# A change to a kernel

A Trainium2 kernel in raw Bass. Each change is traced through the code before it is run; then its result is given, and at the end why.

## The inputs

From the reference program:

~~~python
kernel_name = 'mk_seq_preln_d1_jaxref_r8_09df77'
_drawn_inputs = setup_inputs
def setup_inputs(seed: int=0):
    np.random.seed(seed)
    _w = jnp.asarray
    def _L0_attn_setup():
        import jax, jax.numpy as jnp
        import numpy as np
        HIDDEN = 512
        HEADS = 32
        D_K = HIDDEN // HEADS
        key = jax.random.key(seed)
        ks = jax.random.split(key, 5)
        scale = 1.0 / np.sqrt(HIDDEN)
        x = jax.random.normal(ks[0], (2, 256, HIDDEN), dtype=jnp.float32)
        w_q = jax.random.uniform(ks[1], (HIDDEN, HIDDEN), jnp.float32, -scale, scale)
        w_k = jax.random.uniform(ks[2], (HIDDEN, HIDDEN), jnp.float32, -scale, scale)
        w_v = jax.random.uniform(ks[3], (HIDDEN, HIDDEN), jnp.float32, -scale, scale)
        w_o = jax.random.uniform(ks[4], (HIDDEN, HIDDEN), jnp.float32, -scale, scale)
        return {'x': x, 'w_q': w_q, 'w_k': w_k, 'w_v': w_v, 'w_o': w_o}
    _L0_attn_in = _L0_attn_setup()
    def _L0_ffn_setup():
        import jax, jax.numpy as jnp
        import numpy as np
        import math
        SQRT7 = math.sqrt(7.0)
        EPS = 1e-05
        def int4_quant(x):
            beta = jnp.mean(jnp.abs(x), axis=-1, keepdims=True)
            x_q = jnp.clip(jnp.round(x * SQRT7 / (beta + EPS)), -8, 7)
            return x_q * (beta * SQRT7) / SQRT7
        def int8_quant(x):
            gamma = jnp.max(jnp.abs(x), axis=-1, keepdims=True)
            x_q = jnp.clip(jnp.round(x * 127.0 / (gamma + EPS)), -128, 127)
            return x_q * gamma / 127.0
        def bitlinear(x, w, scale):
            w_mean = jnp.mean(jnp.abs(w))
            w_q = jnp.clip(jnp.round(w / (w_mean + EPS)), -1.0, 1.0)
            w_eff = w_q * w_mean * scale
            return jnp.einsum('...i,oi->...o', x, w_eff)
        key = jax.random.key(seed)
        ks = jax.random.split(key, 4)
        H, I = (512, 1376)
        B, S = (2, 256)
        x = jax.random.normal(ks[0], (B, S, H), dtype=jnp.float32)
        w_gate = jax.random.uniform(ks[1], (I, H), jnp.float32, -1.0, 1.0) / np.sqrt(H)
        w_up = jax.random.uniform(ks[2], (I, H), jnp.float32, -1.0, 1.0) / np.sqrt(H)
        w_down = jax.random.uniform(ks[3], (H, I), jnp.float32, -1.0, 1.0) / np.sqrt(I)
        ones = jnp.ones((1,), jnp.float32)
        return {'x': x, 'w_gate': w_gate, 'w_up': w_up, 'w_down': w_down, 's_gate': ones, 's_up': ones, 's_down': ones}
    _L0_ffn_in = _L0_ffn_setup()
    _d = {'L0_attn_x': _L0_attn_in['x'], 'L0_attn_w_q': _L0_attn_in['w_q'], 'L0_attn_w_k': _L0_attn_in['w_k'], 'L0_attn_w_v': _L0_attn_in['w_v'], 'L0_attn_w_o': _L0_attn_in['w_o'], 'L0_ffn_w_gate': _L0_ffn_in['w_gate'], 'L0_ffn_w_up': _L0_ffn_in['w_up'], 'L0_ffn_w_down': _L0_ffn_in['w_down'], 'L0_ffn_s_gate': _L0_ffn_in['s_gate'], 'L0_ffn_s_up': _L0_ffn_in['s_up'], 'L0_ffn_s_down': _L0_ffn_in['s_down']}
    _x0 = _d['L0_attn_x']
    _d['L0_attn_x'] = jax.random.normal(jax.random.fold_in(jax.random.key(seed), 1), (2, 1024, 512), dtype=_x0.dtype)
    del _x0
    return _d
def setup_inputs(seed=0):
    import zlib
    import numpy as np
    out = dict(_drawn_inputs(seed))
    spreads = {}
    factors = {}
    for name, (base, spread) in spreads.items():
        noise = np.random.default_rng([zlib.crc32(name.encode()), seed]).standard_normal(out[name].shape)
        drawn = base * np.exp(spread * noise) if base else spread * noise
        out[name] = jnp.asarray(drawn.astype(out[name].dtype))
    for name, factor in factors.items():
        out[name] = (out[name] * factor).astype(out[name].dtype)
    return out
~~~

## The kernel

This version passes the check below. Parts that the changes do not touch are left out, as marked.

~~~python
from contextlib import ExitStack
import numpy as np
import concourse.bass as bass
from concourse import mybir
ALU = mybir.AluOpType
ACT = mybir.ActivationFunctionType
AX = mybir.AxisListType
F32 = mybir.dt.float32
BF16 = mybir.dt.bfloat16
FP16 = mybir.dt.float16
I32 = mybir.dt.int32
I16 = mybir.dt.int16
P = 128
BATCH, SEQ, HID = 2, 1024, 512
HEADS, DK = 32, 16
INTER = 1376
# ... lines 17 to 19 left out
MAGIC = 12582912.0
INT_BIAS = 16384.0
MAGIC16 = MAGIC + INT_BIAS
# ... lines 23 to 25 left out
KT = HID // P
# ... lines 27 to 29 left out
GH = 4
HALF = 512
# ... lines 32 to 39 left out
AUX_HIGH, AUX_LOW = 32768.0, 8.0
HALF_RANGE = 32768.0
EXPONENT = 0x7F800000
IT = (INTER + P - 1) // P
ILAST = INTER - (IT - 1) * P
MEAN_BANK = 7
LATE = 2
ROWS_AT = 2
UNIT_TILES = 4 * KEYT + 1
WEIGHT_LOADS = (13, 18, 23)
WEIGHT_SUMS = (14, 19, 24)
WEIGHT_MEANS = (16, 21, 26)
WEIGHT_ROUNDS = (17, 22, 27)
JOBS = 4 * SUPERS
UNITS = 4 * SUPERS
UNIT_ITEMS = 32
SUP_ITEMS = 4 * UNIT_ITEMS
JOBS_AHEAD = 6
S_BANKS, T_BANK, T_BANKS, AV_BANK, JOB_BANK = 3, 3, 3, 6, 7
X_SCALE = 1024.0
W_SCALE = 16.0
CHAIN = (1, 0, 2)
NORM_BANK = (7, 6, 3)
CHUNKS = ((0, 512), (512, 512), (1024, INTER - 1024))
NCH = len(CHUNKS)
WCOL = KT * INTER
DCOL = IT * HID
XRING = 8
TAIL = 16
def build(nc, x, wqT, wkT, wvT, woT, wgT, wuT, wdT, s_gate, s_up, s_down, out):
    ctx = ExitStack()
    with ctx:
        def sb(name, shape, dt):
            return ctx.enter_context(nc.sbuf_tensor(name, shape, dt))
        def sem(name):
            return ctx.enter_context(nc.semaphore(name))
        parts_d = nc.dram_tensor("parts_d", [SUPERS, 2, SH, 2, DK, SEQ], FP16, kind="Internal").ap()
        att_d = nc.dram_tensor("att_d", [BATCH, 2 * DK, SH, SPB, SEQ], F32, kind="Internal").ap()
        rden_d = nc.dram_tensor("rden_d", [BATCH, SH, SPB, SEQ], F32, kind="Internal").ap()
        XV = sb("XV", [P, 4, 4096], F32)
        QK = sb("QK", [P, 2, PAIRS, 2, SEQ], FP16)
        PB = sb("PB", [P, 3, GH, HALF], F32)
        spl = sb("spl", [P, 2, 3, HALF], FP16)
        qk32 = sb("qk32", [P, 2, HALF], F32)
        Vg = sb("Vg", [P, 2, KEYT, GH, 32], F32)
# ... lines 85 to 93 stand in the diff
        ones = sb("ones", [P, P], F32)
        expo = sb("expo", [P, 4], F32)
        bst = sb("bst", [P, 4, 6], F32)
        bag = sb("bag", [P, 4, 2], F32)
        vpe = sb("vpe", [P, 4], F32)
        rstd = sb("rstd", [P, 4], F32)
        mx = sb("mx", [P, 2, 16, 2], F32)
        nm = sb("nm", [P, 2, 16], F32)
        nmr = sb("nmr", [P, 2, 16], F32)
        nmb = sb("nmb", [P, 4, 2, 2, 2], FP16)
        nmT = sb("nmT", [2 * GH, 2, HALF], FP16)
        sqsum = sb("sqsum", [P, 3], F32)
        sqtot = sb("sqtot", [P, 3], F32)
        rnorm = sb("rnorm", [P, 3], F32)
        qkscale = sb("qkscale", [P, 3], F32)
        wscale = sb("wscale", [P, 3], F32)
        vback = sb("vback", [P, 2], F32)
        expscale = sb("expscale", [P, 3], F32)
        wsum = sb("wsum", [P, 3, 4], F32)
        wtot = sb("wtot", [P, 3], F32)
        wmean = sb("wmean", [P, 3], F32)
        wrec = sb("wrec", [P, 3], F32)
        wfac = sb("wfac", [P, 3], F32)
        gu = sb("gu", [P, 3], F32)
        srow = sb("srow", [1, 3], F32)
        scal = sb("scal", [P, 3], F32)
# ... lines 120 to 125 stand in the diff
        hmx = sb("hmx", [P, 2, 4], F32)
        hm = sb("hm", [P, 2, 4], F32)
        fbag = sb("fbag", [P, TILES, 2], F32)
        frstd = sb("frstd", [P, TILES], F32)
        def xin(t):
            if t < 4:
                return PB[:, 0, t]
            if t < BT:
                return XV[:, 3, (t - 4) * HID:(t - 3) * HID]
            return XV[:, 2, (t - BT) * HID:(t - BT + 1) * HID]
        xnr = PB[:, 1]
        tern = [tg[:, :, :].rearrange("p k n -> p (k n)"), tu[:, :, :].rearrange("p k n -> p (k n)"),
                td[:, :, :].rearrange("p k n -> p (k n)")]
        QUARTERS = (INTER, INTER, DCOL // 4)
        DQ = DCOL // 4
        def raw(w, q):
            n = QUARTERS[w]
            return XV[:, (0, 3)[q // 2], q % 2 * n:(q % 2 + 1) * n]
        def ternq(w, q):
            n = (WCOL, WCOL, DCOL)[w] // 4
            return tern[w][:, q * n:(q + 1) * n]
        num = [XV[:, 1, :].rearrange("p (g t) -> p g t", g=SPB), XV[:, 2, :].rearrange("p (g t) -> p g t", g=SPB)]
        rdn = QK[:, :, :, :, :].rearrange("p s q h t -> p (s q h t)").bitcast(F32).rearrange(
            "p (b g t) -> p b g t", b=BATCH, g=SPB)
        den = qk32[:, :, 0:256]
        xh = XV[:, 0, 0:1024].rearrange("p (s n) -> p s n", s=2)
        att = XV[:, 0, 1024:2048].rearrange("p (s g t) -> p s g t", s=2, g=SPB)
        junk = XV[:, 0, 2048:2560]
        hin = XV[:, 3, 0:2 * INTER].rearrange("p (s n) -> p s n", s=2)
        rel = XV[:, 3, 2 * INTER:2 * INTER + 1024].rearrange("p (s n) -> p s n", s=2)
        xr = wqk[:, :, :, :, :].rearrange("p a b k n -> p (a b k n)").bitcast(F32).rearrange("p (t n) -> p t n", t=XRING)
        outt = PB[:, 1, 0:2]
# ... lines 158 to 165 stand in the diff
        wv = PB[:, 2].rearrange("p h n -> p (h n)").bitcast(FP16).rearrange("p (a k n) -> p a k n", a=2, k=KT)
        wpart = [wqk[:, 0], wqk[:, 1], wv]
        xparts = [XV[:, b, :].bitcast(FP16).rearrange("p (a k t) -> p a k t", a=2, k=KT) for b in range(BATCH)]
        crow = OS[0:1, :, :].bitcast(FP16).rearrange("p r n -> p (r n)").rearrange("p (r n) -> p r n", r=2)
        ps = ctx.enter_context(nc.psum_tensor("ps", [P, 8, 512], F32))
        x_in = [sem(f"x_in{r}") for r in range(TILES)]
        s_in, wo_in = sem("s_in"), sem("wo_in")
        raw_in = [[sem(f"raw_in{w}_{h}") for h in range(2)] for w in range(3)]
        consts, ident_ok, id_zero = sem("consts"), sem("ident_ok"), sem("id_zero")
        bn_step, stats, var_ok, rs_ready = sem("bn_step"), sem("stats"), sem("var_ok"), sem("rs_ready")
# ... lines 176 to 182 stand in the diff
        k_stack, q_stack = sem("k_stack"), [sem(f"q_stack{h}") for h in range(2)]
        aux_set, aux_in = sem("aux_set"), sem("aux_in")
        wn_in, wn_sum, wn_psum, wn_tot = [sem(f"wn_in{w}") for w in range(3)], sem("wn_sum"), sem("wn_psum"), sem("wn_tot")
        wn_pow, wn_step, wn_scale, es_ready = sem("wn_pow"), sem("wn_step"), sem("wn_scale"), sem("es_ready")
        w_high, w_low, xl_ready, v_back = sem("w_high"), sem("w_low"), sem("xl_ready"), sem("v_back")
        vg_ready, vg_ones = sem("vg_ready"), sem("vg_ones")
        s_psum, s_used = sem("s_psum"), sem("s_used")
        nm_ready, nm_step, nm_parts = sem("nm_ready"), sem("nm_step"), sem("nm_parts")
        rows_psum, rows_used = sem("rows_psum"), sem("rows_used")
        nm_in = [sem(f"nm_in{r}") for r in range(2)]
        st_psum, probs, av_done = sem("st_psum"), sem("probs"), sem("av_done")
        os_copy, os_out = sem("os_copy"), [sem(f"os_out{r}") for r in range(2)]
        den_in = [sem(f"den_in{b}") for b in range(2)]
        num_in = [sem(f"num_in{b}") for b in range(2)]
        rdn_in = [sem(f"rdn_in{b}") for b in range(2)]
        den_rec, rden_out = sem("den_rec"), sem("rden_out")
        xr_in = [sem(f"xr_in{r}") for r in range(XRING)]
        att_ready, o_psum, x2_ready, f_stats = sem("att_ready"), sem("o_psum"), sem("x2_ready"), sem("f_stats")
        f_bn, f_var, f_rs, xh_ready, x_abs = sem("f_bn"), sem("f_var"), sem("f_rs"), sem("xh_ready"), sem("x_abs")
        q_step, xq_ready, xq_psum, xq_copy = sem("q_step"), sem("xq_ready"), sem("xq_psum"), sem("xq_copy")
        g_psum, u_psum, rel_ready, sq_ready = sem("g_psum"), sem("u_psum"), sem("rel_ready"), sem("sq_ready")
        h_ready, hm_step, hs_ready, y_ready = sem("h_ready"), sem("hm_step"), sem("hs_ready"), sem("y_ready")
        hmx_ready, hw_ready, agu_ready, gu_step, magic_set = (sem("hmx_ready"), sem("hw_ready"), sem("agu_ready"),
                                                              sem("gu_step"), sem("magic_set"))
        qt_psum, qt_copy, d_psum, o_ready = sem("qt_psum"), sem("qt_copy"), sem("d_psum"), sem("o_ready")
        out_done = [sem(f"out_done{r}") for r in range(4)]
        scal_ok, down_zero, waits_carried = sem("scal_ok"), sem("down_zero"), sem("waits_carried")
        block = ctx.enter_context(nc.Block())
        def own_wait(eng, semaphore, value):
            eng.wait_ge(semaphore, value)
            eng.sem_inc(waits_carried, 1)
        def first(n, limit):
            return isinstance(n, int) and n < limit
        def step_items(step):
            found = []
            for j in range(4):
                n = (step + AHEAD) * 4 + j
                found.append((n // SUP_ITEMS, n % SUP_ITEMS // UNIT_ITEMS, n % UNIT_ITEMS))
            return found
        def item_at(sup, unit, k):
            return sup * SUP_ITEMS + unit * UNIT_ITEMS + k
        def item_of(k):
            return k // 8, k // 4 % 2, 1 - k % 2, k // 2 % 2
        def tile_place(at, r, i):
            return UNIT_TILES * at + 4 * r + i + (1 if r > ROWS_AT else 0)
# ... lines 228 to 242 left out
        def pe_tile_transpose(pe, t):
# ... lines 244 to 250 left out
            for k in range(KT):
# ... lines 252 to 254 left out
        def pe_tile_values(pe, t, k):
# ... lines 256 to 264 left out
            for m, (a, b) in enumerate(PRODUCTS):
                last = nc.tensor.matmul(ps[:, 4 + t % 2, :], xparts[t // BT][:, a, k, t % BT * P:(t % BT + 1) * P],
                                        wv[:, b, k, :], start=(k == 0 and m == 0), stop=(k == KT - 1 and m == 2))
            if k == KT - 1:
# ... lines 269 to 278 left out
        def pe_job(pe, n, m):
# ... lines 280 to 296 left out
            last = nc.tensor.matmul(ps[:, job_bank(n), :], wqk[:, qk, a, k, group * P:(group + 1) * P],
                                    xparts[sup // SPB][:, b, k, half * HALF:(half + 1) * HALF],
                                    start=(m == 0), stop=(m == 3 * KT - 1))
            if m == 3 * KT - 1:
# ... lines 301 to 330 left out
        def pe_max_rows(pe, unit):
# ... lines 332 to 337 left out
            dst = ps[0:2 * GH, rows_bank(unit), :].bitcast(FP16)
# ... lines 339 to 358 left out
        def pe_av(pe, sup, step):
# ... lines 360 to 362 left out
            if kt == 0:
                if unit % 2 == 0:
                    pe.wait_ge(vg_ready, sup * 2 + (set_ + 1))
                if at > 0:
                    pe.wait_ge(os_copy, at)
            for h in range(GH):
                last = nc.tensor.matmul(ps[32 * h:32 * h + 32, AV_BANK, :], Vg[:, set_, kt, h, :],
                                        PB[:, (sup * STEPS + step) % 3, h, :], start=(kt == 0), stop=(kt == KEYT - 1))
# ... lines 371 to 502 left out
        def pe_xq_transpose(pe, t):
# ... lines 504 to 507 left out
            for k in range(KT):
                last = nc.tensor.transpose(dst[:, k * P:(k + 1) * P], xh16[:, t % 2, k * P:(k + 1) * P], identb[:])
            last.then_inc(xq_psum, 1)
        def pe_gate_up(pe, t, c):
# ... lines 512 to 514 left out
            for w, bank, done, used in ((tg, 2, g_psum, rel_ready), (tu, 4, u_psum, h_ready)):
                if n >= 2:
                    pe.wait_ge(used, n - 1)
                for k in range(KT):
                    last = nc.tensor.matmul(ps[:, bank + n % 2, 0:width], xqT[:, t % 2, k, :],
                                            w[:, k, at:at + width], start=(k == 0), stop=(k == KT - 1))
                last.then_inc(done, 1)
        def pe_inner_transpose(pe, t):
# ... lines 523 to 525 left out
            for k in (8, 9, 10, 0, 1, 2, 3, 4, 5, 6, 7):
                n = P if k < IT - 1 else ILAST
# ... lines 528 to 532 left out
        def pe_down(pe, t):
# ... lines 534 to 536 left out
            for k in range(IT):
                n = P if k < IT - 1 else ILAST
                last = nc.tensor.matmul(ps[:, 7, :], qiT[0:n, t % 2, k, :], td[0:n, k, :],
                                        start=(k == 0), stop=(k == IT - 1))
# ... lines 541 to 544 left out
        def _(pe):
# ... lines 546 to 555 left out
            for n in range(JOBS_AHEAD):
                for m in range(3 * KT):
# ... lines 558 to 571 left out
            for t in range(TILES):
# ... lines 573 to 575 left out
                for k in range(KT):
# ... lines 577 to 587 left out
            for w in range(3):
                pe.wait_ge(w_tern[w], 4)
# ... lines 590 to 592 left out
                if tile_at(p):
                    pe_gate_up(pe, p, 0)
                    pe_gate_up(pe, p, 1)
                if tile_at(p - 1):
                    pe_inner_transpose(pe, p - 1)
                if tile_at(p):
                    pe_gate_up(pe, p, 2)
                if tile_at(p + 1):
                    pe_xq_transpose(pe, p + 1)
                if p + 2 >= BT and tile_at(p + 2):
                    pe_attention_out(pe, p + 2)
                if tile_at(p - 1):
                    pe_down(pe, p - 1)
        def act_tile_copy(act, t):
            b = t // BT
            act.wait_ge(xt_psum, t + 1)
            nc.scalar.activation(xparts[b][:, 0, :, t % BT * P:(t % BT + 1) * P],
                                 ps[:, tile_bank(t), :].rearrange("p (k t) -> p k t", k=KT), ACT.Copy, scale=X_SCALE)\
                .then_inc(xt_copy, 1)
        def act_value_copy(act, t):
            act.wait_ge(v_psum, t + 1)
            if t == 0:
                act.wait_ge(v_back, 1)
            nc.scalar.activation(XV[:, 3 - t // BT, t % BT * HID:(t % BT + 1) * HID], ps[:, 4 + t % 2, :], ACT.Copy,
                                 scale=vback[:, 1:2])\
                .then_inc(v_copy, 1)
        def act_job(act, n):
            act.wait_ge(job_psum, n + 1)
            if n >= 2:
                act.wait_ge(job_split, n - 1)
            nc.scalar.activation(qk32[:, n % 2, :], ps[:, job_bank(n), :], ACT.Copy,
                                 scale=1.0 / (X_SCALE * W_SCALE)).then_inc(job_copy, 1)
        def act_squares(act, w):
            act.wait_ge(wn_in[w], 16)
            nc.scalar.activation(wpart[w][:, 0].bitcast(BF16), wraw[w], ACT.Square, accum_out=sqsum[:, w:w + 1])\
                .then_inc(wn_sum, 1)
        def act_weights(act, w, c, n):
            act.wait_ge(wn_scale, CHAIN.index(w) + 1)
            act.wait_ge(wn_sum, CHAIN.index(w) + 1)
            nc.scalar.activation(wpart[w][:, 0, :, c:c + n], wraw[w][:, :, c:c + n], ACT.Copy, scale=wscale[:, w:w + 1])\
                .then_inc(w_high, 1)
        def act_abs(act, w, q):
            act.wait_ge(raw_in[w][q // 2], 48 if (w, q // 2) == (2, 1) else 32)
            if w > 0 and q == 0:
                act.wait_ge(w_low, 5)
# ... lines 638 to 643 stand in the diff
            at = sup * STEPS + step
            act.wait_ge(st_psum, n + 1)
            if i == 0 and at >= 3:
                act.wait_ge(av_done, at - 2)
            nc.scalar.activation(PB[:, at % 3, i, :], ps[:, tile_bank_of(tile_place(sup * 4 + step // KEYT, step % KEYT, i)), :],
                                 ACT.Exp, scale=exp_reg).then_inc(probs, 1)
        def act_sums(act, at):
            act.wait_ge(av_done, KEYT * (at + 1))
            act.wait_ge(os_out[at % 2], 16 * (at // 2 + 1))
            nc.scalar.activation(OS[:, at % 2, :], ps[:, AV_BANK, :], ACT.Copy).then_inc(os_copy, 1)
        def act_rows(act, at):
            act.wait_ge(rows_psum, at + 1)
            act.wait_ge(nm_in[at % 2], 32 * (at // 2 + 1))
            nc.scalar.activation(nmT[:, at % 2, :], ps[0:2 * GH, rows_bank(at), :].bitcast(FP16)[:, 0:HALF],
                                 ACT.Copy).then_inc(rows_used, 1)
        def act_superunit(act, sup, last):
            for step in range(STEPS):
                at, r = sup * 4 + step // KEYT, step % KEYT
                if r == 3 and at + 1 < UNITS:
                    act_rows(act, at + 1)
                act_exp(act, sup, step, 0)
                if r == 0 and job_in(at - 1):
                    act_job(act, job_in(at - 1))
                act_exp(act, sup, step, 1)
                act_exp(act, sup, step, 2)
                act_exp(act, sup, step, 3)
                if r == 1 and at > 0:
                    act_sums(act, at - 1)
                if r in (4, 6):
# ... lines 673 to 678 stand in the diff
                act_sums(act, UNITS - 1)
        def act_abs_x(act, t):
            act.wait_ge(xh_ready, t + 1)
            if t >= 4:
                act.wait_ge(xq_ready, t - 3)
            if t >= 1:
                act.wait_ge(x_abs, t)
            nc.scalar.activation(junk, xh[:, t % 2, :], ACT.Abs, scale=1.0 / HID,
                                 accum_out=bsum[:, t % 4:t % 4 + 1]).then_inc(x_abs, 1)
        def act_xq_copy(act, t):
            act.wait_ge(xq_psum, t + 1)
            if t >= 2:
                act.wait_ge(u_psum, (t - 1) * NCH)
            nc.scalar.activation(xqT[:, t % 2].rearrange("p k t -> p (k t)"), ps[:, 1, :].bitcast(I16)[:, 0:HID],
                                 ACT.Copy, bias=-INT_BIAS).then_inc(xq_copy, 1)
        def act_gate(act, t, c):
            n, width = t * NCH + c, CHUNKS[c][1]
            act.wait_ge(g_psum, n + 1)
            if n >= 2:
                act.wait_ge(h_ready, n - 1)
            nc.scalar.activation(rel[:, n % 2, 0:width], ps[:, 2 + n % 2, 0:width], ACT.Relu,
                                 scale=agu[:, t % 2, 0:1]).then_inc(rel_ready, 1)
            act.wait_ge(rel_ready, n + 1)
            nc.scalar.activation(rel[:, n % 2, 0:width], rel[:, n % 2, 0:width], ACT.Square).then_inc(sq_ready, 1)
        def act_inner_round(act, t):
            act.wait_ge(hs_ready, t + 1)
            nc.scalar.activation(hin[:, t % 2, :], hin[:, t % 2, :], ACT.Identity, bias=magic16[:],
                                 scale=hm[:, t % 2, 2:3]).then_inc(y_ready, 1)
        def act_inner_copy(act, t):
            act.wait_ge(qt_psum, t * 2 + 1)
            if t >= 2:
                act.wait_ge(d_psum, t - 1)
            src = ps[:, 1, :].bitcast(I16)
            nc.scalar.activation(qiT[:, t % 2, 8:10, :].rearrange("p k t -> p (k t)"), src[:, 4 * P:6 * P],
                                 ACT.Copy, bias=-INT_BIAS)
            nc.scalar.activation(qiT[0:ILAST, t % 2, 10, :], src[0:ILAST, 6 * P:7 * P],
                                 ACT.Copy, bias=-INT_BIAS).then_inc(qt_copy, 1)
            act.wait_ge(qt_psum, t * 2 + 2)
            nc.scalar.activation(qiT[:, t % 2, 0:8, :].rearrange("p k t -> p (k t)"), ps[:, 6, :].bitcast(I16),
                                 ACT.Copy, bias=-INT_BIAS).then_inc(qt_copy, 1)
        @block.scalar
        def _(act):
            act_squares(act, 1)
            act_tile_copy(act, 0)
            act_tile_copy(act, 1)
            act_squares(act, 0)
            act_tile_copy(act, 2)
            act_tile_copy(act, 3)
            act_weights(act, 1, 0, 256)
            act_tile_copy(act, 4)
            act_tile_copy(act, 5)
            act_weights(act, 0, 0, 256)
            act_tile_copy(act, 6)
            act_tile_copy(act, 7)
            act_squares(act, 2)
            act_job(act, 0)
            act_job(act, 1)
            act_weights(act, 2, 0, HID)
            act_job(act, 2)
            act_job(act, 3)
            act_weights(act, 1, 256, 256)
            act_job(act, 4)
            act_job(act, 5)
            act_weights(act, 0, 256, 256)
            for t in range(TILES):
                if t in EARLY_TRANSPOSES:
                    for n in range(2):
                        act_tile_copy(act, EARLY_TRANSPOSES[t] + n)
                act_value_copy(act, t)
                if t == 11:
                    act_rows(act, 0)
            act.wait_ge(es_ready, 1)
            act.reg_load(exp_reg, expscale[0:1, 2:3].bitcast(I32))
            for sup in range(SUPERS):
# ... lines 753 to 759 stand in the diff
                act_gate(act, p, 1)
                if tile_at(p - 1):
                    act_inner_copy(act, p - 1)
                act_gate(act, p, 2)
                if tile_at(p + 1):
                    act_xq_copy(act, p + 1)
                act_inner_round(act, p)
                if tile_at(p + 2):
                    act_abs_x(act, p + 2)
            act_inner_copy(act, TILES - 1)
        def dve_bn(dve, t):
            dve.wait_ge(x_in[t], 16)
            if t >= 4:
                dve.wait_ge(stats, t // 4)
            nc.vector.bn_stats(bst[:, t % 4, :], xin(t)).then_inc(bn_step, 1)
        def dve_stats(dve, j):
            dve.wait_ge(bn_step, j * 4 + 4)
            if j > 0:
                dve.wait_ge(xn_ready, j * 4)
            for r in range(4):
                last = nc.vector.bn_aggr(bag[:, r, :], bst[:, r, :])
            last.then_inc(stats, 1)
        def dve_normalise(dve, t):
            if t % 4 == 0:
                dve.wait_ge(stats, t // 4 + 1)
                dve.wait_ge(rs_ready, t // 4 + 1)
            if t >= 4:
                dve.wait_ge(xt_psum, t - 3)
            nc.vector.tensor_scalar(xnr[:, t % 4, :], xin(t), bag[:, t % 4, 0:1], rstd[:, t % 4:t % 4 + 1],
                                    ALU.subtract, ALU.mult).then_inc(xn_ready, 1)
        def dve_tiles(dve, j):
            for r in range(4):
                dve_bn(dve, j * 4 + r)
            dve_stats(dve, j)
            for r in range(4):
                dve_normalise(dve, j * 4 + r)
        def dve_total(dve, w):
            dve.wait_ge(w_abs, 4 * w + 4)
            nc.vector.reduce_sum(wtot[:, w:w + 1], wsum[:, w, :], AX.X).then_inc(w_tot, 1)
        def dve_factor(dve, w):
            dve.wait_ge(w_psum, w + 1)
            nc.vector.tensor_scalar(wmean[:, w:w + 1], ps[:, MEAN_BANK, 8 * w:8 * w + 1], 1.0 / (INTER * HID), None, ALU.mult)\
                .then_inc(w_step, 1)
            dve.wait_ge(w_step, 3 * w + 1)
            nc.vector.tensor_scalar(wrec[:, w:w + 1], wmean[:, w:w + 1], Q_EPS, None, ALU.add).then_inc(w_step, 1)
            nc.vector.tensor_tensor(wfac[:, w:w + 1], scal[:, w:w + 1], wmean[:, w:w + 1], ALU.mult)\
# ... lines 806 to 812 left out
        def dve_scales(dve, w):
# ... lines 814 to 816 left out
            nc.vector.tensor_scalar(own, rnorm[:, w:w + 1], HALF_RANGE / float(np.sqrt(HID)), None, ALU.mult)\
# ... lines 818 to 821 left out
            nc.vector.tensor_scalar(wscale[:, w:w + 1], own, W_SCALE, None, ALU.mult).then_inc(wn_scale, 1)
        def dve_exp_scale(dve):
            nc.vector.tensor_tensor(expscale[:, 0:1], qkscale[:, 0:1], qkscale[:, 1:2], ALU.mult).then_inc(wn_step, 1)
# ... lines 825 to 827 left out
            nc.vector.tensor_scalar(expscale[:, 2:3], expscale[:, 1:2], 1.0 / float(np.sqrt(DK)), None, ALU.mult)\
                .then_inc(es_ready, 1)
        def dve_v_back(dve):
            dve.wait_ge(wn_scale, 3)
            nc.vector.tensor_scalar(vback[:, 0:1], wscale[:, 2:3], X_SCALE, None, ALU.mult).then_inc(wn_step, 1)
            dve.wait_ge(wn_step, 9)
            nc.vector.reciprocal(vback[:, 1:2], vback[:, 0:1]).then_inc(v_back, 1)
        def dve_weights(dve, w, c, n, order):
            dve.wait_ge(w_high, order)
            nc.vector.scalar_tensor_tensor(out=wpart[w][:, 1, :, c:c + n], in0=wraw[w][:, :, c:c + n], scalar=wscale[:, w:w + 1],
                                           in1=wpart[w][:, 0, :, c:c + n], op0=ALU.mult, op1=ALU.subtract).then_inc(w_low, 1)
        def dve_tile_rest(dve, t):
            dve.wait_ge(xt_copy, t + 1)
            high = xparts[t // BT][:, 0, :, t % BT * P:(t % BT + 1) * P]
            nc.vector.scalar_tensor_tensor(out=xparts[t // BT][:, 1, :, t % BT * P:(t % BT + 1) * P],
                                           in0=ps[:, tile_bank(t), :].rearrange("p (k t) -> p k t", k=KT), scalar=X_SCALE,
                                           in1=high, op0=ALU.mult, op1=ALU.subtract).then_inc(xl_ready, 1)
# ... lines 845 to 873 left out
        def dve_tail(dve):
            nc.vector.tensor_scalar(wfd[:], wfac[:, 2:3], 1.0 / 127.0, None, ALU.mult).then_inc(scal_ok, 1)
            dve.wait_ge(scal_ok, 2)
            nc.vector.tensor_copy(gu[:, 0:2], wfac[:, 0:2]).then_inc(gu_step, 1)
            nc.vector.tensor_scalar(gu[:, 2:3], wfac[:, 1:2], -1.0, None, ALU.mult).then_inc(gu_step, 1)
# ... lines 879 to 881 left out
            for t in range(BT):
                dve_x2(dve, t)
                if t == 1:
                    for w in range(3):
                        dve.wait_ge(w_tern[w], 4)
# ... lines 887 to 902 left out
        def dve_centre(dve, t):
# ... lines 904 to 906 left out
            nc.vector.tensor_scalar(xh[:, t % 2, :], xr[:, t % XRING, :], fbag[:, t, 0:1], None, ALU.subtract).then_inc(xh_ready, 1)
        def dve_quant(dve, t):
# ... lines 909 to 912 left out
            nc.vector.tensor_scalar(bq[:, s, 0:1], mean, frstd[:, t:t + 1], Q_EPS, ALU.mult, ALU.add).then_inc(q_step, 1)
# ... lines 914 to 916 left out
            nc.vector.tensor_scalar(agu[:, s, :], gu[:], mean, frstd[:, t:t + 1], ALU.mult, ALU.mult).then_inc(agu_ready, 1)
# ... lines 918 to 920 left out
            nc.vector.tensor_scalar(bq[:, s, 2:3], bq[:, s, 1:2], frstd[:, t:t + 1], SQRT7, ALU.mult, ALU.mult)\
                .then_inc(q_step, 1)
            dve.wait_ge(q_step, n + 3)
            nc.vector.tensor_scalar(xh[:, s, :], xh[:, s, :], bq[:, s, 2:3], MAGIC16, ALU.mult, ALU.add).then_inc(q_step, 1)
# ... lines 925 to 927 left out
        def dve_inner(dve, t, c):
# ... lines 929 to 934 left out
            nc.vector.tensor_tensor(chunk, ps[:, 4 + n % 2, 0:width], rel[:, n % 2, 0:width], ALU.mult).then_inc(h_ready, 1)
# ... lines 936 to 938 left out
        def dve_inner_scale(dve, t):
# ... lines 940 to 947 left out
            nc.vector.tensor_scalar(h[:, 0:1], top, agu[:, s, 2:3], Q_EPS, ALU.mult, ALU.add).then_inc(hm_step, 1)
            nc.vector.tensor_scalar(h[:, 3:4], top, agu[:, s, 2:3], wfd[:, 0:1], ALU.mult, ALU.mult).then_inc(hw_ready, 1)
# ... lines 950 to 952 left out
            nc.vector.tensor_scalar(h[:, 2:3], h[:, 1:2], agu[:, s, 1:2], 127.0, ALU.mult, ALU.mult).then_inc(hs_ready, 1)
        def dve_out(dve, t):
# ... lines 955 to 958 left out
            nc.vector.scalar_tensor_tensor(out=outt[:, t % 2, :], in0=ps[:, 7, :], scalar=hm[:, t % 2, 3:4],
                                           in1=xr[:, t % XRING, :], op0=ALU.mult, op1=ALU.add).then_inc(o_ready, 1)
# ... lines 961 to 963 left out
        def _(dve):
# ... lines 965 to 999 left out
            dve_weights(dve, 2, 0, HID, 3)
# ... lines 1001 to 1025 left out
                if tile_at(p - 2):
                    dve_out(dve, p - 2)
                if p >= 1 and tile_at(p + 1):
                    dve_quant(dve, p + 1)
                if p == 2:
                    dve_reciprocal(dve, 1)
                if tile_at(p):
                    for c in range(NCH):
                        dve_inner(dve, p, c)
                    dve_inner_scale(dve, p)
                if tile_at(p + 2):
                    if p + 2 >= BT:
                        dve_x2(dve, p + 2)
                    dve_centre(dve, p + 2)
        def cast(out_, in_):
            return nc.gpsimd.tensor_scalar(out_, in_, 1.0, 0.0, ALU.mult, ALU.add)
        def pool_split_job(pool, n):
            s = n % 2
            own_wait(pool, job_copy, n + 1)
            if n >= 2:
                own_wait(pool, parts_out[s], 32 * (n // 2))
            cast(spl[:, s, 0, :], qk32[:, s, :]).then_inc(spl_step, 1)
            own_wait(pool, spl_step, n + 1)
            nc.gpsimd.tensor_tensor(spl[:, s, 1, :], qk32[:, s, :], spl[:, s, 0, :], ALU.subtract).then_inc(job_split, 1)
        def pool_split_max(pool, sup, unit):
            s = unit % 2
            n = sup * 12 + unit * 3
            own_wait(pool, nm_ready, sup * 4 + (unit + 1))
            if sup * 4 + unit >= 1:
                own_wait(pool, rows_psum, sup * 4 + unit)
            v = nm[:, s, :].rearrange("p (q h) -> p q h", h=2)
            w = nmr[:, s, :].rearrange("p (q h) -> p q h", h=2)
            high = nmb[:, :, :, 0, :].rearrange("p q s h -> p (q s) h")
            low = nmb[:, :, :, 1, :].rearrange("p q s h -> p (q s) h")
            nc.gpsimd.tensor_scalar(high, v, 1.0 / AUX_HIGH, 0.0, ALU.mult, ALU.add).then_inc(nm_step, 1)
            own_wait(pool, nm_step, n + 1)
            nc.gpsimd.tensor_scalar(w, high, AUX_HIGH, 0.0, ALU.mult, ALU.add).then_inc(nm_step, 1)
            own_wait(pool, nm_step, n + 2)
            nc.gpsimd.tensor_tensor(w, v, w, ALU.subtract).then_inc(nm_step, 1)
            own_wait(pool, nm_step, n + 3)
            nc.gpsimd.tensor_scalar(low, w, 1.0 / AUX_LOW, 0.0, ALU.mult, ALU.add).then_inc(nm_parts, 1)
        def pool_values(pool, sup, set_, batch, group):
            if isinstance(batch, int):
                src = XV[:, 3 - batch, :].rearrange("p (k n) -> p k n", k=KEYT)
            else:
                flat = XV[:, 2:4, :].rearrange("p a n -> p (a n)")
# ... lines 1072 to 1086 stand in the diff
                if at + 1 < UNITS:
                    pool_split_max(pool, (at + 1) // 4, (at + 1) % 4)
                if job_in(at - 1):
                    pool_split_job(pool, job_in(at - 1))
                if step == 0:
                    own_wait(pool, av_done, sup * STEPS)
                    pool_values(pool, sup, 1, batch, group)
                if step == 2 * KEYT and not last:
                    own_wait(pool, av_done, sup * STEPS + 16)
                    pool_values(pool, sup + 1, 0, nbatch, ngroup)
                if at == UNITS - 3:
                    pool_att(pool, 0)
                    pool_att(pool, 1)
# ... lines 1100 to 1108 stand in the diff
            b, at = t // BT, t % BT * P
            if t == 0:
                pool.wait_ge(num_in[0], 16)
                pool.wait_ge(rdn_in[0], 64)
                for w in range(3):
                    pool.wait_ge(w_tern[w], 4)
            if t == BT:
                pool.wait_ge(num_in[1], 16)
                pool.wait_ge(rdn_in[1], 64)
            if t >= 2:
                own_wait(pool, o_psum, t - 1)
            nc.gpsimd.tensor_tensor(att[:, t % 2, :, :], num[b][:, :, at:at + P], rdn[:, b, :, at:at + P], ALU.mult)\
                .then_inc(att_ready, 1)
        def pool_rstd(pool, t):
            r = t % 4
            own_wait(pool, f_stats, t + 1)
            nc.gpsimd.tensor_scalar(vpe[:, r:r + 1], fbag[:, t, 1:2], LN_EPS, 1.0, ALU.add, ALU.mult).then_inc(f_var, 1)
            own_wait(pool, f_var, t + 1)
            nc.gpsimd.tensor_tensor(frstd[:, t:t + 1], vpe[:, r:r + 1], expo[:, r:r + 1], ALU.pow).then_inc(f_rs, 1)
        @block.gpsimd
        def _(pool):
            g = nc.gpsimd
            g.memset(expo[:], -0.5).then_inc(consts, 1)
            g.memset(ident[:], 0.0).then_inc(id_zero, 1)
            pool.wait_ge(id_zero, 1)
            g.affine_select(out=ident[:], in_=ident[:], compare_op=ALU.not_equal, fill=1.0, base=0,
                            pattern=[[-1, P]], channel_multiplier=1).then_inc(ident_ok, 1)
# ... lines 1136 to 1141 stand in the diff
                if not first(j, 1):
                    own_wait(pool, xn_ready, j * 4)
                g.tensor_scalar(vpe[:], bag[:, :, 1], LN_EPS, 1.0, ALU.add, ALU.mult).then_inc(var_ok, 1)
                own_wait(pool, var_ok, j + 1)
                g.tensor_tensor(rstd[:], vpe[:], expo[:], ALU.pow).then_inc(rs_ready, 1)
            for m in (identb, identh):
                g.memset(m[:], 0.0).then_inc(id_zero, 1)
            pool.wait_ge(id_zero, 3)
            for m in (identb, identh):
                g.affine_select(out=m[:], in_=m[:], compare_op=ALU.not_equal, fill=1.0, base=0,
                                pattern=[[-1, P]], channel_multiplier=1).then_inc(ident_ok, 1)
            g.memset(Vg[:, :, :, :, :], 1.0).then_inc(vg_ones, 1)
            g.memset(crow[:, 0, :], AUX_HIGH).then_inc(aux_set, 1)
            g.memset(crow[:, 1, :], AUX_LOW).then_inc(aux_set, 1)
            rstds(0)
            rstds(1)
            def norm_root(w):
                own_wait(pool, wn_tot, CHAIN.index(w) + 1)
                g.tensor_tensor(rnorm[:, w:w + 1], sqtot[:, w:w + 1], expo[:, 0:1], ALU.pow).then_inc(wn_pow, 1)
            norm_root(1)
            norm_root(0)
            pool_split_job(pool, 0)
            norm_root(2)
            for job in (1, 2, 3):
                pool_split_job(pool, job)
            rstds(2)
            pool_split_job(pool, 4)
            pool_split_job(pool, 5)
            rstds(3)
            own_wait(pool, vg_ones, 1)
            own_wait(pool, v_copy, BT)
            pool_values(pool, 0, 0, 0, 0)
            own_wait(pool, vg_ready, 1)
            pool_split_max(pool, 0, 0)
            own_wait(pool, v_copy, TILES)
            for sup in range(SUPERS):
                pool_superunit(pool, sup, sup // SPB, sup % SPB, (sup + 1) // SPB, (sup + 1) % SPB, sup == SUPERS - 1)
            for t in range(TILES):
                pool_rstd(pool, t)
                if t + 2 < TILES:
                    pool_att(pool, t + 2)
        def sp_parts_out(sp, n):
            sup, qk, half = job_of(n)
            sp.wait_ge(job_split, n + 1)
            for part in range(2):
# ... lines 1187 to 1279 left out
        def sp_weight_half(sp, w, h):
            if w == 0:
                if h == 0:
                    sp.wait_ge(job_psum, 4 * SPB)
                else:
                    sp.wait_ge(vg_ready, 2 * SPB)
            else:
                sp.wait_ge(w_tern[w - 1], 2 * h + 2)
            if w < 2:
                for q in (2 * h, 2 * h + 1):
                    sp.dma_start(raw(w, q), (wgT, wuT)[w][q * P:(q + 1) * P, :]).then_inc(raw_in[w][h], 16)
                return
            w = wdT[0:(IT - 1) * P, :].rearrange("(k p) n -> p k n", p=P)
# ... lines 1293 to 1295 left out
            k0, off = c0 // HID, c0 % HID
            dst, src_k, c = XV[:, s, 0:half], k0, 0
            if off:
                sp.dma_start(dst[:, 0:HID - off], w[:, k0, off:HID]).then_inc(landed, 16)
                c, src_k = HID - off, k0 + 1
            n = min((half - c) // HID, IT - 1 - src_k)
            sp.dma_start(dst[:, c:c + n * HID].rearrange("p (k n) -> p k n", n=HID), w[:, src_k:src_k + n, :])\
                .then_inc(landed, 16)
            c, src_k = c + n * HID, src_k + n
            if src_k < IT - 1:
                sp.dma_start(dst[:, c:half], w[:, src_k, 0:half - c]).then_inc(landed, 16)
            else:
                sp.dma_start(dst[0:ILAST, c:half], wdT[(IT - 1) * P:, :]).then_inc(landed, 16)
# ... lines 1309 to 1359 left out
def kernel(**inputs):
# ... lines 1361 to 1363 left out
    arrays = {"x": np.ascontiguousarray(x.reshape(TOK, HID))}
# ... lines 1365 to 1371 left out
    out = nc.dram_tensor("out", (TOK, HID), F32, kind="ExternalOutput").ap()
    build(nc, out=out, **args)
    r = run_bass_kernel_spmd(nc, [arrays], core_ids=[0])
    return r.results[0]["out"].reshape(BATCH, SEQ, HID)
~~~

## The check

Each version is built for the chip and then run in the instruction-level simulator with its race detector on. The run must end, and the outputs must be finite and agree with the reference within bounds. A version can fail by a data race, a semaphore race, a deadlock, NaN or inf, wrong values, a read of memory that it has not written, or a refusal by the build. The simulator fills memory that was never written with NaN and refuses most reads of bytes that still belong to an earlier tile. The race detector takes semaphore waits and drains, with what follows from them, as order. Queue order serves between TensorE's matmuls and transposes, except in the row-tile case below; on another engine it does not order a compute instruction's write after an earlier compute instruction's read, whatever the distance. It also counts as data races, when nothing orders them, two engines on one PSUM bank and 32-partition quadrant, reads included; two matmuls from different row tiles of one tiling mode into one bank and quadrant; and two Pool instructions in which different Q7 cores both read or both write the same 16 partitions, the cores being counted from each operand's start partition. A wait on an engine's compute instruction covers its earlier compute instructions. Most reads of SBUF or PSUM bytes last written under another tensor's name are refused, padding included.

## Change 1, to the kernel above

~~~diff
--- before.py
+++ after.py
@@ -85,9 +85,9 @@
         wqk = sb("wqk", [P, 2, 2, KT, HID], FP16)
         wo = sb("wo", [P, KT, HID], F32)
         OS = sb("OS", [P, 2, HALF], F32)
-        tg = sb("tg", [P, KT, INTER], FP16)
-        tu = sb("tu", [P, KT, INTER], FP16)
-        td = sb("td", [P, IT, HID], FP16)
+        tg = sb("tg", [P, KT, INTER], BF16)
+        tu = sb("tu", [P, KT, INTER], BF16)
+        td = sb("td", [P, IT, HID], BF16)
         ident = sb("ident", [P, P], F32)
         identb = sb("identb", [P, P], BF16)
         identh = sb("identh", [P, P], FP16)
@@ -120,6 +120,7 @@
         wfd = sb("wfd", [P, 1], F32)
         magic = sb("magic", [P, 1], F32)
         magic16 = sb("magic16", [P, 1], F32)
+        magic_neg = sb("magic_neg", [P, 1], F32)
         bsum = sb("bsum", [P, 4], F32)
         bq = sb("bq", [P, 2, 3], F32)
         agu = sb("agu", [P, 2, 3], F32)
@@ -158,8 +159,8 @@
         vgb = Vg[:, :, :, :, :].rearrange("p s k h d -> p (s k h d)").bitcast(BF16)
         xh16 = xh.bitcast(BF16).rearrange("p s (n two) -> p s n two", two=2)[:, :, :, 0]
         hin16 = hin.bitcast(BF16).rearrange("p s (n two) -> p s n two", two=2)[:, :, :, 0]
-        xqT = vgb[:, 1024:2048].bitcast(FP16).rearrange("p (s k t) -> p s k t", s=2, k=KT)
-        qiT = PB[:, 2].rearrange("p h n -> p (h n)").bitcast(FP16)[:, 0:2 * IT * P].rearrange(
+        xqT = vgb[:, 1024:2048].rearrange("p (s k t) -> p s k t", s=2, k=KT)
+        qiT = PB[:, 2].rearrange("p h n -> p (h n)").bitcast(BF16)[:, 0:2 * IT * P].rearrange(
             "p (s k t) -> p s k t", s=2, k=IT)
         wraw = [t[:, :, :].rearrange("p k n -> p (k n)").bitcast(F32)[:, 0:KT * HID].rearrange("p (k n) -> p k n", k=KT)
                 for t in (td, tu)] + [wo[:, :, :]]
@@ -176,7 +177,7 @@
         xn_ready, xt_psum, xt_copy = sem("xn_ready"), sem("xt_psum"), sem("xt_copy")
         v_psum, v_copy = sem("v_psum"), sem("v_copy")
         w_abs, w_tot, w_psum, w_fac, w_step = sem("w_abs"), sem("w_tot"), sem("w_psum"), sem("w_fac"), sem("w_step")
-        w_round, w_min, w_tern = ([sem(f"{name}{w}") for w in range(3)] for name in ("w_round", "w_min", "w_tern"))
+        w_round, w_tern = ([sem(f"{name}{w}") for w in range(3)] for name in ("w_round", "w_tern"))
         s_psum3 = sem("s_psum3")
         job_psum, job_copy, job_split, spl_step = sem("job_psum"), sem("job_copy"), sem("job_split"), sem("spl_step")
         parts_out = [sem(f"parts_out{r}") for r in range(2)]
@@ -638,6 +639,11 @@
             if w == 2 and q == 3:
                 act.wait_ge(down_zero, 1)
             nc.scalar.activation(ternq(w, q), raw(w, q), ACT.Abs, accum_out=wsum[:, w, q:q + 1]).then_inc(w_abs, 1)
+        def act_ternary(act, w, q):
+            if w == 0 and q == 0:
+                act.wait_ge(magic_set, 2)
+            act.wait_ge(w_round[w], q + 1)
+            nc.scalar.activation(ternq(w, q), raw(w, q), ACT.Sign, bias=magic_neg[:]).then_inc(w_tern[w], 1)
         exp_reg = nc.scalar.alloc_register("exp_reg")
         def act_exp(act, sup, step, i):
             n = sup * 4 * STEPS + 4 * step + i
@@ -673,6 +679,8 @@
                     for w in range(3):
                         if at - WEIGHT_SUMS[w] in (0, 1):
                             act_abs(act, w, 2 * (at - WEIGHT_SUMS[w]) + r // 6)
+                        if at - WEIGHT_ROUNDS[w] in (0, 1):
+                            act_ternary(act, w, 2 * (at - WEIGHT_ROUNDS[w]) + r // 6)
                 if last and step in (22, 24):
                     act_abs_x(act, (step - 22) // 2)
             if last:
@@ -753,7 +761,6 @@
                 act_superunit(act, sup, sup == SUPERS - 1)
             for w in range(3):
                 act.wait_ge(w_tern[w], 4)
-            act.wait_ge(magic_set, 1)
             act_xq_copy(act, 0)
             for p in range(TILES):
                 act_gate(act, p, 0)
@@ -1072,15 +1079,11 @@
                 src = flat[:, bass.ds((1 - batch) * 4096, 4096)].rearrange("p (k n) -> p k n", k=KEYT)
             src = src[:, :, bass.ds(group * P + set_ * 64, 64)].rearrange("p k (h d) -> p k h d", h=GH)
             nc.gpsimd.tensor_copy(Vg[:, set_, :, :, 0:DK], src).then_inc(vg_ready, 1)
-        def pool_ternary(pool, w, q):
+        def pool_round(pool, w, q):
             if q == 0:
                 own_wait(pool, w_fac, w + 1)
             own_wait(pool, w_abs, 4 * w + 4)
             nc.gpsimd.tensor_scalar(raw(w, q), raw(w, q), wrec[:, w:w + 1], MAGIC, ALU.mult, ALU.add).then_inc(w_round[w], 1)
-            own_wait(pool, w_round[w], q + 1)
-            nc.gpsimd.tensor_scalar(raw(w, q), raw(w, q), MAGIC + 1.0, MAGIC - 1.0, ALU.min, ALU.max).then_inc(w_min[w], 1)
-            own_wait(pool, w_min[w], q + 1)
-            nc.gpsimd.tensor_scalar(ternq(w, q), raw(w, q), MAGIC, 1.0, ALU.subtract, ALU.mult).then_inc(w_tern[w], 1)
         def pool_superunit(pool, sup, batch, group, nbatch, ngroup, last):
             for step in range(0, STEPS, KEYT):
                 at = sup * 4 + step // KEYT
@@ -1100,9 +1103,10 @@
                 for w in range(3):
                     if at - WEIGHT_ROUNDS[w] in (0, 1):
                         for q in range(2 * (at - WEIGHT_ROUNDS[w]), 2 * (at - WEIGHT_ROUNDS[w]) + 2):
-                            pool_ternary(pool, w, q)
-                if at == WEIGHT_ROUNDS[1] + 1:
+                            pool_round(pool, w, q)
+                if at == WEIGHT_ROUNDS[1] + 2:
                     own_wait(pool, w_tern[1], 4)
+                    own_wait(pool, vg_ready, 2 * (at // 4) + 2)
                     nc.gpsimd.memset(XV[ILAST:P, 3, 2 * DQ - HID:2 * DQ], 0.0).then_inc(down_zero, 1)
                     pool.wait_ge(down_zero, 1)
         def pool_att(pool, t):
@@ -1136,6 +1140,7 @@
             g.memset(ones[:], 1.0).then_inc(consts, 1)
             g.memset(magic[:], MAGIC).then_inc(consts, 1)
             g.memset(magic16[:], MAGIC16).then_inc(magic_set, 1)
+            g.memset(magic_neg[:], -MAGIC).then_inc(magic_set, 1)
             pool.wait_ge(consts, 1)
             def rstds(j):
                 own_wait(pool, stats, j + 1)
~~~

### Trace

1. Hunks in order.
- `tg`, `tu`, `td` go from FP16 to BF16, both 2 bytes.
- `magic_neg [P,1]` F32 is added.
- `xqT` and `qiT` become BF16 views of the same bytes.
- The `w_min` semaphores go.
- `act_ternary` is added: it reads `raw(w,q)` in XV slot 0 or 3, writes `ternq(w,q)`, waits `magic_set` and `w_round[w]`, and increments `w_tern[w]`.
- It is called at units 17-18, 22-23 and 27-28, at r = 4 and 6.
- ACT's `magic_set` 1 wait before `act_xq_copy` goes.
- `pool_ternary` shrinks to `pool_round`.
- The `down_zero` memset moves from unit 23 to 24 and gains a `vg_ready` wait.
- A memset of `magic_neg` raises `magic_set` to 2.

2. Types. `pe_gate_up` multiplies `xqT` by `tg`/`tu`, and `pe_down` multiplies `qiT` by `td`; both operands of each pair are now BF16. The values are -8..7, -128..127 and -1, 0, 1, all exact in BF16's 8 significant bits. `wraw` bitcasts `td` and `tu` to F32, and the byte counts are unchanged. `act_abs` writes BF16 throwaway values into `ternq`; the needed result is `wsum`, in F32. The PSUM source of both copies is still read as I16, and `bias=-INT_BIAS` is applied in FP32 before the output conversion.

3. Does Sign equal the removed min, max and subtract? `pool_round` leaves MAGIC + r with r an integer, since spacing at 12582912 is 1. ScalarE evaluates `scale * in + bias` as one FP32 fused operation, so x - MAGIC is exactly r. With r in {-2..2}, Sign gives -1, 0 or 1, which is the clip. r = 0 gives a zero input; the mathematical Sign there is 0. The Trainium skill (ScalarE: Activation LUTs) gives a 1-ULP budget for sign and allows a `[128,1]` bias pointer, so `magic_neg[:]` is legal.

4. Is `magic_neg` written before its read? Pool increments `magic_set` for `magic16`, then for `magic_neg`. ACT waits `magic_set` 2 at w=0, q=0, unit 17. Every later ternary and `act_inner_round` follow that on the same queue, so removing the old wait loses nothing. Any other waiter for 1 still means `magic16`, since that memset increments first on an engine whose completions are counted in order.

5. Does the Sign write to `ternq` race with the throwaway write of `act_abs` on the same engine? `pool_round` has `own_wait(pool, w_abs, 4 * w + 4)`, so for w=0 all four abs operations are complete. ACT then waits `w_round[0]` q+1. The chain abs, round, Sign orders both the write after write on `ternq` and the Pool update of `raw` after the abs read. For w=2 the values are 12 and q+1, with the same result.

6. Refills. `sp_weight_half(1, h)` waits `w_tern[0]` 2h+2. Half 0 overwrites `raw(0,0)` and `raw(0,1)`, and a count of 2 means Signs 0 and 1 have read them. Half 1 needs 4. Each Sign waited for its round, so the DMA is also behind Pool's write. For w=2 the half spans 2816 columns of slot 0 or 3, while the w=1 data spans 2752; counts 2 and 4 cover exactly that slot's two quarters. `w_tern[w]` has a single incrementing engine.

7. The memset at unit 24. It covers `XV[96:128, 3, 2304:2816]`; DQ = 1408. That overlaps `raw(1,3)`, columns 1376:2752, so `w_tern[1]` 4 is required and present. Through ACT's `w_round` waits it also covers Pool's own rounds. The load of the last tile writes partitions 0:96 of columns 2304:2816: c0 = 2816, k0 = 5, off = 256, pieces end at 256, 2304 and 2816. The two writers are disjoint. Can `vg_ready` reach 2*(24//4)+2 = 14? There is one before the loop, two in each of supers 0..5 making 13, and set 1 of super 6 at step 0 makes 14, issued earlier in the same unit. It can.

8. Is `down_zero` in time? `act_abs(2,3)` runs at unit 25, r = 6, and Pool sets it in unit 24. `pool_round(2,3)` comes after `pool.wait_ge(down_zero, 1)`. Zero rows round to MAGIC and Sign gives 0.

9. Deadlock: ACT unit 17 at r = 4 now waits for Pool's unit 17 round. Pool's items before it are `pool_split_max` for unit 18, the job split, and at some units `pool_values`.
- The max split is already needed by `act_rows(at+1)` at r = 3.
- The job split waits `job_copy` from ACT's r = 0.
- At unit 18, `pool_values` waits `av_done` 4*32+16 = 144; `act_sums(17)` at r = 1 already waited 8*18 = 144.
- At unit 22 both are 176, and at unit 28 both are 224.

Each Pool prerequisite is met before ACT reaches r = 4.

10. `w_fac` comes from the mean units 16, 21 and 26, one unit earlier by the constants. The DVE and PE call sites are left out. Sums at 14-15, 19-20 and 24-25 never share a unit with rounds.

11. SP: loads at 18 and 23 wait for ACT units 17 and 22 at r = 6, and their second halves presumably for units 18 and 23. They formerly waited for Pool in those units. ACT's later progress needs SP's stacks and rows of its current unit; those lines are left out, but no printed line puts a load ahead of them. Pool unit 24 waits for ACT unit 23, which needs only Pool unit 23.

12. Reuse of XV after w=2. `pool_att(0)` at unit 29 writes slot 0 columns 1024:1536, after `w_tern[w]` 4 for all three; ACT finishes these in unit 28, so the wait is satisfiable. `junk` at 2048:2560 is an ACT write over bytes ACT's Sign read, and queue order would not suffice. `act_abs_x` waits `xh_ready`, from DVE, whose `dve_tail` waits `w_tern[w]` 4 at t == 1. The exact place of the first centring is in left-out lines; it writes `xh` over `raw(2,0)` and so depends on that same wait. `act_gate` writes `rel` from column 2752, overlapping `raw(2,3)`, after ACT's explicit `w_tern` waits.

13. Removed waits: the `w_round` and `w_min` self-waits guarded only the removed Pool operations. No printed line still names `w_min`. Growth is a few bytes.

14. Weighing: no fault follows from the printed lines. The riskiest new access is ACT's Sign reading `raw` and writing `ternq` between Pool and the SP refill. It is closed by `act.wait_ge(w_round[w], q + 1)` before it and `sp.wait_ge(w_tern[w - 1], 2 * h + 2)` after it. The remaining doubt is a cycle through unprinted SP, PE or DVE lines. The forecast is that this version passes.

Verdict before the run: it passes the check (chance of passing: 85 in 100).

### Result

The version passed the check. It also gave the right result on a Trainium2 chip.

## Why change 1 passed

A near version failed with a data race:

~~~text
RaceCondition: Serialization hazard (Pool instruction with Q7 core 6 writing SBUF partitions 96-111 then Pool instruction with Q7 core 0 writing SBUF partitions 96-111): the earlier instruction is Pool instruction #216 and engine Pool is only synchronized with Pool instructions through #214 when the current instruction issues; two Q7 cores both reading, or both writing, the same 16 SBUF partitions at the same time can corrupt data and hang the Pool engine (seen on trn2 hardware). Make the Pool engine wait for the earlier instruction's completion before it issues the current one.
Earlier instruction:
[cut]
~~~

From that version to this one:

~~~diff
--- before.py
+++ after.py
@@ -1107,4 +1107,5 @@
                 if at == WEIGHT_ROUNDS[1] + 2:
                     own_wait(pool, w_tern[1], 4)
+                    own_wait(pool, vg_ready, 2 * (at // 4) + 2)
                     nc.gpsimd.memset(XV[ILAST:P, 3, 2 * DQ - HID:2 * DQ], 0.0).then_inc(down_zero, 1)
                     pool.wait_ge(down_zero, 1)
~~~

The weak place is the moved memset. `XV[ILAST:P, ...]` starts at partition 96 (1376 - 10*128), so Q7 core 0 writes partitions 96-111 there, while a Pool instruction starting at partition 0 uses core 6 for them. By the message's rule, Pool must wait for that earlier instruction's completion first.

Before the change, the memset stood in unit 23 behind `own_wait(pool, w_tern[1], 4)`. Pool itself incremented `w_tern[1]` just before, so the wait covered all earlier Pool work. Now ACT increments it. It still proves the rounds done, but not the later `nc.gpsimd.tensor_copy(Vg[:, set_, :, :, 0:DK], src).then_inc(vg_ready, 1)`, issued at step 0 of unit 24, shortly before the memset.

The near version lacks only `own_wait(pool, vg_ready, 2 * (at // 4) + 2)`. It failed on instruction #216, core 6 then core 0 on partitions 96-111, with Pool synchronized only through #214. #216 is likely that copy; the message does not name the tensors. The new wait asks for 14: one copy before the loop, twelve in supers 0 to 5, and this one. A wait on an engine's compute instruction covers its earlier compute instructions, so it orders all preceding Pool work. `pool.wait_ge(down_zero, 1)` protects the other side.

The trace in hindsight. The forecast was right. Step 7 came nearest: it counted `vg_ready` to 14 correctly, but asked only whether 14 can be reached. It never asked why the line is there, and no step compared the Q7 cores of the memset with those of the preceding copy. Step 14 therefore named the wrong riskiest access: the near version failed at the memset, not at ACT's Sign.

Step 11's "which needs only Pool unit 23" holds only as far as Pool's work goes: ACT's unit 23 also waits for `st_psum` and `av_done` from PE and `os_out` from the output DMAs. Step 9 concludes that each Pool prerequisite is met before r = 4, but it leaves out the job split's wait on `parts_out[s]`, which the output DMAs raise.

Step 11 also rests on left-out SP lines and a "presumably", step 12 on the unprinted place of `dve_centre`, and step 7 on the unprinted value of `c0`. The pass settles the doubt about a cycle through unprinted SP, PE or DVE lines for this version. The separately reported chip run gave the right result.

To carry over. When a Pool semaphore's increments move to another engine, recheck each Pool self-wait on it: it may no longer cover recent Pool instructions, which matters before a Pool instruction whose operand starts at another partition and so maps other Q7 cores to the same 16 partitions.
